# Macaron transformer block: half FFN, causal rotary attention, half FFN

A Trainium2 kernel in raw Bass, and a series of changes to it. Each change is traced through the code, then its result is given.

The kernel runs three phases, and each engine's program is ordered against the others by explicit semaphores. Phase a takes eight chunks of 512 tokens through layer norm, a half-weighted feed-forward and the rotary q, k and v projections, with q and k stored as three bf16 parts. Phase b takes 16 groups of four heads: 38 score items per group stream through the three banks of `s_ps` for the row maxima, which become three extra rows of `q_st`, and 12 units of scores are then exponentiated into a ring of three `probs` buffers and summed in `pv_ps`. Phase c projects the attention output and applies the second feed-forward. The first scores of phase b overlap the last chunk of phase a: the tensor engine interleaves `first_scores` with `qk` and `values`, and the vector engine reduces most of those scores in `beside`.

## The inputs

The reference program's inputs, by name, type and shape:

~~~text
L0_attn_x: float32 [4, 1024, 256]
L0_attn_Wq_sem: float32 [128, 256]
L0_attn_Wk_sem: float32 [128, 256]
L0_attn_Wq_geo: float32 [128, 256]
L0_attn_Wk_geo: float32 [128, 256]
L0_attn_Wv: float32 [256, 256]
L0_attn_Wo: float32 [256, 256]
L0_ffn_proj1: float32 [1024, 256]
L0_ffn_proj1_bias: float32 [1024]
L0_ffn_proj2: float32 [256, 1024]
L0_ffn_proj2_bias: float32 [256]
L0_ffn_gate_w: float32 [256, 8]
~~~

## The kernel

This version passes the check below. Parts that the changes do not touch are left out, as marked.

~~~python
from contextlib import ExitStack
import numpy as np
import concourse.bass as bass
from concourse import mybir
F32 = mybir.dt.float32
F32R = mybir.dt.float32r
BF16 = mybir.dt.bfloat16
ALU = mybir.AluOpType
ACT = mybir.ActivationFunctionType
AX = mybir.AxisListType
P = 128
B, S, D, HID, H = 4, 1024, 256, 1024, 16
DQ, DV = 16, 16
CH = 512
NCH = B * S // CH
CPB = S // CH
TT = CH // P
KT = D // P
MT = HID // P
GH = 4
HG = H // GH
NG = B * HG
QT = S // P
NPART = 3
Q_BLOCKS = (0, 0, 1, 1, 0, 2)
K_BLOCKS = (0, 1, 0, 1, 2, 0)
NB = len(Q_BLOCKS)
ROWS = NB * DQ
ROWS_M = ROWS + NPART
VW = 32
EPS = 1e-5
SCALE = 0.25
NEG = -3.0e38
RING = 3
PASSES = ((0, 0), (1, 0), (0, 1))
UNITS = [(c, j) for c in range(2) for j in range(4 * (c + 1))]
NU = len(UNITS)
def unit_span(c, j):
    q0 = max(CH * c, P * j)
    return q0, CH * (c + 1) - q0
DIAG = [u for u, (c, j) in enumerate(UNITS) if unit_span(c, j)[0] == P * j]
def score_items():
    items = []
    for i in range(QT):
        for part, k0 in enumerate(range(0, P * (i + 1), CH)):
            w = min(CH, P * (i + 1) - k0)
            per = min(GH, CH // w)
            items += [(i, part, tuple(range(h, h + per)), k0, w) for h in range(0, GH, per)]
    return items
ITEMS = score_items()
NI = len(ITEMS)
FIRST_HALF = sum(i < 4 for i, *_ in ITEMS)
STREAM = [("S", k) for k in range(NI)]
STREAM.insert(FIRST_HALF + 4, ("T0", 0))
STREAM.insert(3, ("T1", 0))
NS = len(STREAM)
BANKS = 3
assert NS % BANKS == RING % BANKS + 1
def spread_stream():
    widths = [unit_span(*unit)[1] for unit in UNITS]
    columns = []
    for u, w in enumerate(widths):
        masks = 2 * P if u in DIAG else 0
        columns += [2 * w + masks, 2 * w + masks, 5 * widths[u - 1]]
    total, done, steps, x = sum(columns), 0, [], 0
    for c in columns:
        done += c
        end = max(x, round(NS * done / total))
        steps.append(range(x, end))
        x = end
    assert x == NS
    return steps
STEPS = spread_stream()
class Programs:
    def __init__(self, sync, gpsimd, scalar, vector, tensor, **signals):
        self.sync, self.gpsimd, self.scalar, self.vector, self.tensor = sync, gpsimd, scalar, vector, tensor
        self.signals = signals
def wait(eng, sem, value):
    if not isinstance(value, int) or value > 0:
        eng.wait_ge(sem, value)
def hold(eng, sem, value, passed):
    if not isinstance(value, int) or value > 0:
        eng.wait_ge(sem, value)
        eng.sem_inc(passed, 1)
def macaron(nc, x, w1t, w2t, wqkt, wvt, wot, b1, b2, cos, sin, out):
    ctx = ExitStack()
    with ctx:
        sem = lambda name: ctx.enter_context(nc.semaphore(name))
        sb = lambda c, name, shape, dt=F32: c.enter_context(nc.sbuf_tensor(name, shape, dt))
        ps = lambda c, name, shape, dt=F32: c.enter_context(nc.psum_tensor(name, shape, dt))
        q_parts_d = nc.dram_tensor("q_parts_d", (B, NPART, H * DQ, S), BF16).ap()
        k_parts_d = nc.dram_tensor("k_parts_d", (B, NPART, H * DQ, S), BF16).ap()
        o_d = nc.dram_tensor("o_d", (NG * GH * VW, S), F32).ap()
# ... lines 94 to 108 left out
        with ExitStack() as cctx:
# ... lines 110 to 134 left out
            def _(dve):
                first_maxima, attention = b.vector(dve)
                a.vector(dve, first_maxima)
                attention()
                c.vector(dve)
            @block.tensor
            def _(pe):
                first_scores, attention = b.tensor(pe)
                early, rest = c.tensor(pe)
                a.tensor(pe, first_scores)
                attention(lambda: a.signals["all_done"](pe), early)
                rest()
def mm3(nc, out, w, acts, w_last, k, nk):
    for n, (pw, pa) in enumerate(PASSES):
        last = nc.tensor.matmul(out, w(pw), acts(pa), start=(k == 0 and n == 0),
                                stop=(k == nk - 1 and n == len(PASSES) - 1))
    return last
def phase_a(nc, sems, ctx, sb, ps, x, x1, v_all, weights_d, weights_kept, small_d, b1_sb, hb2, ident, neg_half,
            q_parts_d, k_parts_d):
    sem = lambda name: sems.enter_context(nc.semaphore(name))
    x_in = sb(ctx, "x_in", [P, TT, D])
    xt = [sb(ctx, "xt0", [P, 2, KT, CH], F32R)]
    NGB = 4
# ... lines 158 to 200 left out
    def first_free(eng):
# ... lines 202 to 204 left out
        eng.wait_ge(h_lo, MT * NCH)
    def all_done(eng):
        eng.wait_ge(y_done, TT * NCH)
        eng.wait_ge(x1_ready, TT * NCH)
# ... lines 209 to 214 left out
    def sync(sp, load_first):
        def load(t):
            wait(sp, xn_ready[0], TT * t)
            wait(sp, base_ready, TT * t)
            sp.dma_start(x_in[:], x_v[bass.ds(t, 1)].rearrange("o p a d -> (o p) a d")).then_inc(x_loaded, 16)
# ... lines 220 to 223 left out
                for jj in range(2):
                    d = dst[bass.ds(s // CPB, 1), 2 * (i % 2) + jj, :, :, bass.ds((s % CPB) * CH, CH)]
                    sp.dma_start(d.rearrange("o c n q -> (o c) n q"),
                                 parts[64 * jj:64 * jj + 64, i]).then_inc(stored[i], 16)
        for i in range(4):
            sp.sem_inc(stored[i], 32)
        load(0)
        for n, (src, _, _, _) in enumerate(weights):
            sp.dma_start(stage[n][:], src.rearrange("(k p) n -> p k n", p=P)).then_inc(w_loaded[n], 16)
            if n == 1:
                for dst, src in small:
                    sp.dma_start(dst, src).then_inc(small_loaded, 16)
        load(1)
        with sp.Fori(1, NCH - 1) as t:
            load(t + 1)
            store(t - 1)
        first_free(sp)
        for i in range(4):
            sp.wait_ge(stored[i], 32 * (CPB + 1))
# ... lines 243 to 245 left out
    def gpsimd(pool, constants, first_buffers):
# ... lines 247 to 251 left out
        def residual_base(t):
            hold(pool, x_loaded, 16 * (t + 1), pool_passed)
            for a in range(TT):
                nc.gpsimd.tensor_tensor(x1[:, bass.ds(TT * t + a, 1), :].rearrange("p o d -> p (o d)"),
                                        x_in[:, a], hb2[:], ALU.add).then_inc(base_ready, 1)
        nc.gpsimd.memset(ident[:], 0.0).then_inc(consts, 1)
        nc.gpsimd.memset(neg_half[:], -0.5).then_inc(consts, 1)
        pool.wait_ge(consts, 2)
        nc.gpsimd.affine_select(out=ident[:], in_=ident[:], compare_op=ALU.not_equal, fill=1.0,
                                base=0, pattern=[[-1, P]], channel_multiplier=1).then_inc(consts, 1)
        rstd_of(0, 0)
        pool.wait_ge(hb2_ready, 1)
        residual_base(0)
        constants()
# ... lines 266 to 277 left out
    def scalar(act):
# ... lines 279 to 282 left out
        def upper(t, m):
            act.wait_ge(gelu_done, MT * t + m + 1)
            nc.scalar.activation(h[:, 0, m], g[:, m % NGB], ACT.Copy).then_inc(h_hi, 1)
        def gelus(t, ms):
            for m in ms:
# ... lines 288 to 291 left out
        def xt_upper(n, t):
            for k in range(KT):
                act.wait_ge(xt_ps_ready[n], KT * t + k + 1)
                nc.scalar.activation(xt[n][:, 0, k], tr_ps[:, k], ACT.Copy).then_inc(xt_hi[n], 1)
        def qkv_parts(s):
            for i in range(4):
                act.wait_ge(stored[i], 32 * (s + 1))
                if i % 2 == 0:
                    act.wait_ge(qkv_done, 6 * s + i + 1)
                    src = qkv_ps[:, i % 2]
                else:
                    act.wait_ge(rope_step, 8 * s + 4 * (i // 2) + 4)
                    src = rot[:]
                nc.scalar.activation(parts[:, i, 0], src, ACT.Copy).then_inc(part0, 1)
                act.wait_ge(res_ready, 4 * s + i + 1)
                nc.scalar.activation(parts[:, i, 1], res[:, i % 2], ACT.Copy).then_inc(part1, 1)
            for n in range(2):
                act.wait_ge(qkv_done, 6 * s + 5 + n)
                dst = v_all[:, bass.ds(s // CPB, 1), :, bass.ds(s % CPB, 1), 2 * n:2 * n + 2, :]
                nc.scalar.activation(dst.rearrange("p o g e a c -> p (o g) (e a) c"),
                                     qkv_ps[:, n].rearrange("p (a g c) -> p g a c", a=2, g=HG),
                                     ACT.Copy).then_inc(v_evac, 1)
        def body(t, first=False, last=False):
            gelus(t, range(0, MT // 2))
            if not first:
                xt_upper(1, t - 1)
            gelus(t, range(MT // 2, MT))
            if not last:
                xt_upper(0, t + 1)
            if not first:
                qkv_parts(t - 1)
        def weight_upper(n):
            act.wait_ge(w_loaded[n], 16)
            nc.scalar.activation(weights[n][1][:, 0], stage[n][:], ACT.Copy).then_inc(w_hi, 1)
        act.sem_inc(v_evac, 2)
        weight_upper(0)
        xt_upper(0, 0)
        act.wait_ge(small_loaded, 16 * len(small))
        nc.scalar.activation(hb2[:], hb2[:], ACT.Copy, scale=0.5).then_inc(hb2_ready, 1)
        for n in range(1, len(weights)):
            weight_upper(n)
        act.wait_ge(w_lo, 2)
        body(0, first=True)
        with act.Fori(1, NCH - 1) as t:
            body(t)
        body(NCH - 1, last=True)
        xt_upper(1, NCH - 1)
        qkv_parts(NCH - 1)
    def vector(dve, first_maxima):
        def src_of(n, t, a):
            return x_in[:, a] if n == 0 else x1[:, bass.ds(TT * t + a, 1), :].rearrange("p o d -> p (o d)")
# ... lines 343 to 353 left out
        def ln_apply(n, t):
            if n == 0:
                wait(dve, xt_ps_ready[1], KT * (t - 1))
            else:
                dve.wait_ge(xt_ps_ready[0], KT * (t + 2) if not isinstance(t, int) else KT * min(t + 2, NCH))
            dve.wait_ge(rstd_ready[n], t + 1)
            for a in range(TT):
# ... lines 361 to 367 left out
        def xt_lower(n, t):
            for k in range(KT):
                dve.wait_ge(xt_hi[n], KT * t + k + 1)
                nc.vector.tensor_tensor(xt[n][:, 1, k], tr_ps[:, k], xt[n][:, 0, k].bitcast(F32),
                                        ALU.subtract).then_inc(xt_lo[n], 1)
# ... lines 373 to 376 left out
        def qkv_parts(s, beside=None):
            for i in range(4):
                if beside:
                    beside(i)
                if i % 2:
                    dve.wait_ge(qkv_done, 6 * s + i + 1)
                    at = bass.ds((s % CPB) * CH, CH)
                    step = 8 * s + 4 * (i // 2)
                    if i == 3:
                        dve.wait_ge(part2, 4 * s + 2)
                    nc.vector.tensor_tensor(rot[:], qkv_ps[:, 1], cos_sb[:, at], ALU.mult).then_inc(rope_step, 1)
                    nc.vector.tensor_tensor(res[0:64, 1], qkv_ps[64:128, 1], sin_sb[64:128, at], ALU.mult).then_inc(rope_step, 1)
                    nc.vector.tensor_tensor(res[64:128, 1], qkv_ps[0:64, 1], sin_sb[0:64, at], ALU.mult).then_inc(rope_step, 1)
                    dve.wait_ge(rope_step, step + 3)
                    nc.vector.tensor_tensor(rot[:], rot[:], res[:, 1], ALU.add).then_inc(rope_step, 1)
                dve.wait_ge(part0, 4 * s + i + 1)
                src = rot[:] if i % 2 else qkv_ps[:, 0]
                if i >= 2:
                    dve.wait_ge(part2, 4 * s + i - 1)
                nc.vector.tensor_tensor(res[:, i % 2], src, parts[:, i, 0], ALU.subtract).then_inc(res_ready, 1)
                if i:
                    part_two(s, i - 1)
            part_two(s, 3)
            dve.wait_ge(part2, 4 * s + 4)
        def residual(t):
            dve.wait_ge(base_ready, TT * (t + 1))
            for a in range(TT):
                dve.wait_ge(y_done, TT * t + 2 * (a // 2) + 2)
                place = x1[:, bass.ds(TT * t + a, 1), :].rearrange("p o d -> p (o d)")
                nc.vector.scalar_tensor_tensor(place, y_ps[:, a // 2, (a % 2) * D:(a % 2 + 1) * D], 0.5, place,
                                               ALU.mult, ALU.add).then_inc(x1_ready, 1)
        def body(t, first=False, last=False):
            h_lower(t, range(0, MT // 2))
            if not last:
                ln_stats(0, t + 1)
            if not first:
                xt_lower(1, t - 1)
            if not last:
                ln_apply(0, t + 1)
            h_lower(t, range(MT // 2, MT))
            if not last:
                xt_lower(0, t + 1)
            if not first:
                qkv_parts(t - 1)
            residual(t)
            ln_stats(1, t)
            if last:
                first_maxima(0)
                first_maxima(1)
            ln_apply(1, t)
# ... lines 427 to 433 left out
        xt_lower(0, 0)
        for n in range(1, len(weights)):
            weight_lower(n)
        dve.wait_ge(w_lo, len(weights))
        dve.wait_ge(small_loaded, 16 * len(small))
        body(0, first=True)
        with dve.Fori(1, NCH - 1) as t:
            body(t)
        body(NCH - 1, last=True)
        first_maxima(2)
        xt_lower(1, NCH - 1)
        def beside(i):
            for k in ((3, 4, 5), (6, 7), (8, 9), (10, 11))[i]:
                first_maxima(k)
        qkv_parts(NCH - 1, beside)
    def tensor(pe, first_scores):
        def transposes(n, t):
            pe.wait_ge(xn_ready[n], TT * (t + 1))
            if n == 0:
                wait(pe, xt_lo[1], KT * (t - 1))
            else:
                wait(pe, xt_lo[0], KT * (t + 2) if not isinstance(t, int) else KT * min(t + 2, NCH))
            for k in range(KT):
                for a in range(TT):
                    last = nc.tensor.transpose(tr_ps[:, k, P * a:P * (a + 1)], xn[:, a, P * k:P * (k + 1)], ident[:])
                last.then_inc(xt_ps_ready[n], 1)
        def ffn_up(t, ms):
# ... lines 461 to 467 left out
        def ffn_down(t, a):
            if a == 0:
                if isinstance(t, int) and t == 0:
                    pe.wait_ge(w_lo, len(weights))
                wait(pe, x1_ready, TT * t)
            for k in range(MT):
# ... lines 474 to 477 left out
            last.then_inc(y_done, 1)
        def qk(s, m):
            if m == 0:
                pe.wait_ge(xt_lo[1], KT * (s + 1))
            if m < 2:
                pe.wait_ge(v_evac, 2 * s + m + 1)
            else:
                pe.wait_ge(res_ready, 4 * s + m - 1)
            for k in range(KT):
                last = mm3(nc, qkv_ps[:, m % 2], lambda p: wqk[:, p, k, P * m:P * (m + 1)],
                           lambda p: xt[1][:, p, k], None, k, KT)
            last.then_inc(qkv_done, 1)
        def values(s, n):
            pe.wait_ge(res_ready, 4 * s + 3 + n)
            for a in range(2):
                for k in range(KT):
                    tile = 2 * n + a
                    last = mm3(nc, qkv_ps[:, n, a * D:(a + 1) * D],
                               lambda p: xt[1][:, p, k, P * tile:P * (tile + 1)],
                               lambda p: wv[:, p, k], None, k, KT)
            last.then_inc(qkv_done, 1)
        def body(t, first=False, last=False):
            ffn_up(t, range(0, MT // 2))
            if not first:
                transposes(1, t - 1)
            ffn_up(t, range(MT // 2, MT))
            if not last:
                transposes(0, t + 1)
            for a in range(TT):
                if not first:
                    if a == 0:
                        qk(t - 1, 0)
                        qk(t - 1, 1)
                    elif a < 3:
                        qk(t - 1, a + 1)
                    else:
                        values(t - 1, 0)
                ffn_down(t, a)
            if not first:
                values(t - 1, 1)
        pe.wait_ge(consts, 3)
        transposes(0, 0)
        pe.wait_ge(w_lo, 1)
        body(0, first=True)
        with pe.Fori(1, NCH - 1) as t:
            body(t)
        body(NCH - 1, last=True)
        pe.wait_ge(gelu_done, MT * NCH)
        pe.wait_ge(x1_ready, TT * NCH)
        for k in range(3):
            first_scores(k)
        transposes(1, NCH - 1)
        first_scores(3)
        first_scores(4)
        first_scores(5)
        qk(NCH - 1, 0)
        first_scores(6)
        qk(NCH - 1, 1)
        first_scores(7)
        qk(NCH - 1, 2)
        first_scores(8)
        first_scores(9)
        qk(NCH - 1, 3)
        first_scores(10)
        first_scores(11)
        values(NCH - 1, 0)
        first_scores(12)
        values(NCH - 1, 1)
    return Programs(sync, gpsimd, scalar, vector, tensor, all_done=all_done)
FIRST = 12
def phase_b_small(nc, ctx, sb):
    ident_bf = sb(ctx, "ident_bf", [P, P], BF16)
    mask_bf = sb(ctx, "mask_bf", [P, P], BF16)
    mask_t_bf = sb(ctx, "mask_t_bf", [P, P], BF16)
    nmax = [sb(ctx, f"nmax{n}", [P, GH, 4]) for n in range(2)]
    pmax = sb(ctx, "pmax", [P, GH, 4, 2])
    n_res = [sb(ctx, f"n_res{n}", [P, GH, 4]) for n in range(2)]
    n_part = [sb(ctx, f"n_part{n}", [P, NPART, GH, 4], BF16) for n in range(2)]
    n_row = [sb(ctx, f"n_row{n}", [NPART * GH * 4, P], BF16) for n in range(2)]
    return ident_bf, mask_bf, mask_t_bf, nmax, pmax, n_res, n_part, n_row
def phase_b(nc, sems, ctx, sb, ps, small, v_all, q_parts_d, k_parts_d, o_d):
    sem = lambda name: sems.enter_context(nc.semaphore(name))
    q_st, k_st, va, probs = [], [], [], []
    for n in range(RING):
        q_st.append(sb(ctx, f"q_st{n}", [P, 2, GH, CH], BF16))
        k_st.append(sb(ctx, f"k_st{n}", [P, GH, S], BF16))
        va.append(sb(ctx, f"va{n}", [P, QT, GH, VW]))
        if n == 0:
            probs = [sb(ctx, f"probs{m}", [P, GH, CH]) for m in range(RING)]
    ident_bf, mask_bf, mask_t_bf, nmax, pmax, n_res, n_part, n_row = small
    o_sb = [sb(ctx, f"o_sb{n}", [P, CH]) for n in range(2)]
    st_ps = [ps(ctx, f"st_ps{n}", [P, 2, CH]) for n in range(2)]
    s_ps = ps(ctx, "s_ps", [P, BANKS, CH])
    pv_ps = ps(ctx, "pv_ps", [P, CH])
    loaded = [sem(f"stack_loaded{n}") for n in range(RING)]
    consts, ones_rows, va_ready = sem("b_consts"), sem("ones_rows"), sem("va_ready")
    s_done, max_done, nmax1_ready = sem("s_done"), sem("max_done"), sem("nmax1_ready")
    nt_done, n_row_ready, split_step = sem("nt_done"), sem("n_row_ready"), sem("split_step")
    m_rows = [sem(f"m_rows{n}") for n in range(2)]
    st_done, exp_done, pv_done = (sem(n) for n in ("st_done", "exp_done", "pv_done"))
    o_ready, pool_passed = sem("o_ready"), sem("b_pool_passed")
    o_stored = [sem(f"o_stored{n}") for n in range(2)]
    NCONST = 6
    PER_LOAD = 16 * 3 * NB
    qs_v = q_parts_d.rearrange("b n (e h r) q -> b n e r h q", h=GH, r=DQ)
    ks_v = k_parts_d.rearrange("b n (e h r) q -> b n e r h q", h=GH, r=DQ)
    o_v = o_d.rearrange("(g p) q -> g p q", p=P)
    v_v = v_all[:].rearrange("p b g c a w -> p (b g) (c a) w")
    def groups(eng, body):
        body(0, 0)
        with eng.Fori(0, (NG - 1) // RING - 1) as i:
            for r in range(1, RING + 1):
                body(RING * i + r, r % RING)
        for g in range(NG - RING, NG):
            body(g, g % RING)
    def is_last(g):
        return isinstance(g, int) and g == NG - 1
    def sync(sp):
        def load(g, r):
            for n in range(NB):
                rows = slice(DQ * n, DQ * (n + 1))
                src = ks_v[bass.ds(g // HG, 1), K_BLOCKS[n], bass.ds(g % HG, 1)]
                sp.dma_start(k_st[r][rows], src.rearrange("o e r h q -> (o e r) h q")).then_inc(loaded[r], 16)
                for half in range(2):
                    src = qs_v[bass.ds(g // HG, 1), Q_BLOCKS[n], bass.ds(g % HG, 1), :, :, CH * half:CH * (half + 1)]
                    sp.dma_start(q_st[r][rows, half], src.rearrange("o e r h q -> (o e r) h q")).then_inc(loaded[r], 16)
        def max_rows(half, g, r):
            sp.wait_ge(n_row_ready, 2 * g + half + 1)
            sp.dma_start(q_st[r][ROWS:ROWS_M, half].rearrange("p h (t q) -> p (h t) q", q=P),
                         n_row[half][:]).then_inc(m_rows[half], 16)
        def store(c, g):
            sp.wait_ge(o_ready, 2 * g + c + 1)
            sp.dma_start(o_v[bass.ds(g, 1), :, CH * c:CH * (c + 1)].rearrange("o p q -> (o p) q"),
                         o_sb[c][:]).then_inc(o_stored[c], 16)
        def body(g, r, steps):
            max_rows(1, g, r)
            if not isinstance(g, int) or g + 2 < NG:
                sp.wait_ge(st_done, 2 * NU * g + 1)
                load(g + 2, (r + 2) % RING)
            if isinstance(g, int) and g in steps:
                sp.wait_ge(st_done, 2 * NU * g + 1)
                steps[g]()
            if not isinstance(g, int) or g + 1 < NG:
                max_rows(0, g + 1, (r + 1) % RING)
            store(0, g)
            store(1, g)
        def main(steps):
            load(1, 1)
            max_rows(0, 0, 0)
            groups(sp, lambda g, r: body(g, r, steps))
            for c in range(2):
                sp.wait_ge(o_stored[c], 16 * NG)
        return lambda: load(0, 0), main
    def gpsimd(pool):
        def constants():
            nc.gpsimd.memset(ident_bf[:], 0.0).then_inc(consts, 1)
            nc.gpsimd.memset(mask_bf[:], 0.0).then_inc(consts, 1)
            nc.gpsimd.memset(mask_t_bf[:], 0.0).then_inc(consts, 1)
            pool.wait_ge(consts, 3)
            nc.gpsimd.affine_select(out=mask_t_bf[:], in_=mask_t_bf[:], compare_op=ALU.is_ge, fill=NEG, base=0,
                                    pattern=[[1, P]], channel_multiplier=-1).then_inc(consts, 1)
            nc.gpsimd.affine_select(out=ident_bf[:], in_=ident_bf[:], compare_op=ALU.not_equal, fill=1.0, base=0,
                                    pattern=[[-1, P]], channel_multiplier=1).then_inc(consts, 1)
            nc.gpsimd.affine_select(out=mask_bf[:], in_=mask_bf[:], compare_op=ALU.is_ge, fill=NEG, base=0,
                                    pattern=[[-1, P]], channel_multiplier=1).then_inc(consts, 1)
        def ones(r):
            nc.gpsimd.memset(k_st[r][ROWS:ROWS_M], 1.0).then_inc(ones_rows, 1)
            pool.wait_ge(ones_rows, 2 * r + 1)
            nc.gpsimd.memset(va[r][:, :, :, DV:VW], 1.0).then_inc(ones_rows, 1)
            hold(pool, ones_rows, 2 * r + 2, pool_passed)
        def values(g, r):
            nc.gpsimd.tensor_copy(va[r][:, :, :, 0:DV],
                                  v_v[:, bass.ds(g, 1), :, :].rearrange("p o j (h d) -> p (o j) h d", h=GH)
                                  ).then_inc(va_ready, 1)
        def split(half, g):
            k = 2 * g + half
            wait(pool, nt_done, k - 1)
            if half == 0:
                hold(pool, max_done, NI * g + FIRST_HALF, pool_passed)
            else:
                hold(pool, nmax1_ready, g + 1, pool_passed)
            nc.gpsimd.tensor_copy(n_part[half][:, 0], nmax[half][:]).then_inc(split_step, 1)
            pool.wait_ge(split_step, 4 * k + 1)
            nc.gpsimd.tensor_tensor(n_res[half][:], nmax[half][:], n_part[half][:, 0], ALU.subtract).then_inc(split_step, 1)
            hold(pool, split_step, 4 * k + 2, pool_passed)
            nc.gpsimd.tensor_copy(n_part[half][:, 1], n_res[half][:]).then_inc(split_step, 1)
            pool.wait_ge(split_step, 4 * k + 3)
            nc.gpsimd.tensor_tensor(n_part[half][:, 2], n_res[half][:], n_part[half][:, 1], ALU.subtract).then_inc(split_step, 1)
        def body(g, r):
            split(1, g)
            if not is_last(g):
                values(g + 1, (r + 1) % RING)
                split(0, g + 1)
        def first_buffers():
            ones(0)
            values(0, 0)
        def main():
            pool.wait_ge(split_step, 4)
            ones(1)
            ones(2)
            groups(pool, body)
        return constants, first_buffers, lambda: split(0, 0), main
    def vector(dve):
        def maxima(g, k, r):
            i, part, heads, _, w = ITEMS[k]
            dve.wait_ge(s_done, NI * g + k + 1)
            bank = (r + STREAM.index(("S", k))) % BANKS
            src = s_ps[:, bank, 0:w * len(heads)].rearrange("p (h k) -> p h k", k=w)
            h0, h1 = heads[0], heads[-1] + 1
            if i < 4:
                nc.vector.tensor_reduce(nmax[0][:, h0:h1, i], src, axis=AX.X, op=ALU.max, negate=True).then_inc(max_done, 1)
            else:
                nc.vector.tensor_reduce(pmax[:, h0:h1, i - 4, part], src, axis=AX.X, op=ALU.max).then_inc(max_done, 1)
        def all_maxima(g, r, first=0):
            for k in range(first, NI):
                maxima(g, k, r)
            dve.wait_ge(max_done, NI * (g + 1))
            nc.vector.tensor_reduce(nmax[1][:], pmax[:], axis=AX.X, op=ALU.max, negate=True).then_inc(nmax1_ready, 1)
        def body(g, r):
            if not is_last(g):
                all_maxima(g + 1, (r + 1) % RING)
        def main():
            all_maxima(0, 0, FIRST)
            groups(dve, body)
        return lambda k: maxima(0, k, 0), main
    def scalar(act, steps):
        def row(half, g, r):
            bank = (r + STREAM.index((f"T{half}", 0))) % BANKS
            act.wait_ge(nt_done, 2 * g + half + 1)
            wait(act, m_rows[half], 16 * g)
            nc.scalar.activation(n_row[half][:], s_ps[0:NPART * GH * 4, bank, 0:P], ACT.Copy).then_inc(n_row_ready, 1)
        def exps(g, u, r):
            _, w = unit_span(*UNITS[u])
            for hp in range(2):
                act.wait_ge(st_done, 2 * (NU * g + u) + hp + 1)
                if hp == 0:
                    wait(act, pv_done, NU * g + u - RING + 1)
                nc.scalar.activation(probs[u % RING][:, 2 * hp:2 * hp + 2, 0:w], st_ps[hp][:, :, 0:w], ACT.Exp,
                                     scale=SCALE).then_inc(exp_done, 1)
                if (u, hp) == T_AT[1]:
                    row(1, g, (r + 1) % RING)
                if (u, hp) == T_AT[0] and not is_last(g):
                    row(0, g + 1, (r + 1) % RING)
        def evacuate(c, g):
            last_unit = 3 if c == 0 else NU - 1
            act.wait_ge(pv_done, NU * g + last_unit + 1)
            wait(act, o_stored[c], 16 * g)
            nc.scalar.activation(o_sb[c][:], pv_ps[:], ACT.Copy).then_inc(o_ready, 1)
        def body(g, r):
            for u in range(NU):
                exps(g, u, r)
                if is_last(g) and u in steps:
                    steps[u]()
                if u == 4:
                    evacuate(0, g)
                if u == 0 and not (isinstance(g, int) and g == 0):
                    evacuate(1, g - 1)
            if is_last(g):
                evacuate(1, g)
        row(0, 0, 0)
        groups(act, body)
    def tensor(pe):
        def slot_free(g, x):
            if isinstance(g, int) and g == NG:
                return
            y = x - BANKS
            g, y = (g, y) if y >= 0 else (g - 1, y + NS)
# ... lines 745 to 753 left out
        def stream(g, x, r):
            kind, k = STREAM[x]
            bank = (r + x) % BANKS
            slot_free(g, x)
            if kind == "S":
                _, _, heads, k0, w = ITEMS[k]
                i = ITEMS[k][0]
                for n, hd in enumerate(heads):
                    o = s_ps[:, bank, n * w:(n + 1) * w]
                    diagonal = k0 + w == P * (i + 1)
                    last = nc.tensor.matmul(o, q_st[r][0:ROWS, i // 4, hd, P * (i % 4):P * (i % 4 + 1)],
                                            k_st[r][0:ROWS, hd, k0:k0 + w], start=True, stop=not diagonal)
                    if diagonal:
                        last = nc.tensor.matmul(o[:, w - P:w], ident_bf[:], mask_bf[:], start=False, stop=True)
                last.then_inc(s_done, 1)
                return
            half = int(kind[1])
            pe.wait_ge(split_step, 8 * g + 4 if kind == "T0" else 8 * g)
            nc.tensor.matmul(s_ps[0:NPART * GH * 4, bank, 0:P], n_part[half][:].rearrange("p n h t -> p (n h t)"),
                             ident_bf[:], start=True, stop=True).then_inc(nt_done, 1)
        def scores(g, u, hp, r):
            c, j = UNITS[u]
            q0, w = unit_span(c, j)
            if j == 0 and hp == 0:
                pe.wait_ge(m_rows[c], 16 * (g + 1))
            wait(pe, exp_done, 2 * (NU * g + u) + hp - 1)
            for n in range(2):
                hd = 2 * hp + n
                last = nc.tensor.matmul(st_ps[hp][:, n, 0:w], k_st[r][0:ROWS_M, hd, P * j:P * (j + 1)],
                                        q_st[r][0:ROWS_M, c, hd, q0 - CH * c:q0 - CH * c + w],
                                        start=True, stop=u not in DIAG)
                if u in DIAG:
                    last = nc.tensor.matmul(st_ps[hp][:, n, 0:P], ident_bf[:], mask_t_bf[:], start=False, stop=True)
            last.then_inc(st_done, 1)
        def sums(g, u, r):
            c, j = UNITS[u]
            q0, w = unit_span(c, j)
            pe.wait_ge(exp_done, 2 * (NU * g + u) + 2)
            if j == 0:
                wait(pe, o_ready, 2 * g + c)
                if c == 0:
                    pe.wait_ge(va_ready, g + 1)
            for hd in range(GH):
                last = nc.tensor.matmul(pv_ps[VW * hd:VW * (hd + 1), q0 - CH * c:q0 - CH * c + w],
                                        va[r][:, j, hd, :], probs[u % RING][:, hd, 0:w],
                                        start=j == 0, stop=j == 4 * (c + 1) - 1)
            last.then_inc(pv_done, 1)
        def body(g, r, steps):
            nxt = (r + 1) % RING
            def stream_step(u, n):
                for x in STEPS[3 * u + n]:
                    if x == 0 and not is_last(g):
                        pe.wait_ge(loaded[nxt], PER_LOAD * ((g + 1) // RING + 1))
                    if not is_last(g) or STREAM[x][0] == "T1":
                        stream(g + 1, x, nxt)
            for u in range(NU):
                scores(g, u, 0, r)
                stream_step(u, 0)
                scores(g, u, 1, r)
                stream_step(u, 1)
                if u:
                    sums(g, u - 1, r)
                elif not (isinstance(g, int) and g == 0):
                    sums(g - 1, NU - 1, (r - 1) % RING)
                stream_step(u, 2)
                if is_last(g) and u in steps:
                    steps[u]()
            if is_last(g):
                sums(g, NU - 1, r)
        def first_scores(k):
            if k == 0:
                pe.wait_ge(consts, NCONST)
                pe.wait_ge(loaded[0], PER_LOAD)
            stream(0, STREAM.index(("S", k)), 0)
        def main(banks_free, steps):
            for x in range(STREAM.index(("S", FIRST)) + 1, NS):
                stream(0, x, 0)
            banks_free()
            pe.wait_ge(ones_rows, 2 * RING)
            groups(pe, lambda g, r: body(g, r, steps))
        return first_scores, main
    return Programs(sync, gpsimd, scalar, vector, tensor, o_stored=o_stored, o_ready=o_ready, n_row_ready=n_row_ready)
T_AT = {n: next((k // 3, min(k % 3, 1)) for k in range(3 * NU) if STREAM.index((f"T{n}", 0)) in STEPS[k])
        for n in range(2)}
def phase_c(nc, sems, ctx, sb, ps, b, x1, w1, w2, wo, b1_sb, hb2, ident, neg_half, o_d, out):
    sem = lambda name: sems.enter_context(nc.semaphore(name))
    h = sb(ctx, "c_h", [P, 2, MT, CH], F32R)
    NGB = 4
# ... lines 842 to 868 left out
    def sync(sp):
        def load(t):
            wait(sp, att_ready, t)
            for k in range(KT):
                for s, dst in ((0, num), (1, den)):
                    src = o_v[bass.ds(t // CPB, 1), k, s, :, :, bass.ds((t % CPB) * CH, CH)]
                    sp.dma_start(dst[:, k, :], src.rearrange("o e r q -> (o e) r q")).then_inc(o_loaded, 16)
        def store(t):
            sp.wait_ge(y_ready, TT * (t + 1))
            sp.dma_start(out_v[bass.ds(t, 1)].rearrange("o p a d -> (o p) a d"), y[:]).then_inc(y_stored, 16)
        def early(t):
            sp.wait_ge(b.signals["o_stored"][t], 16 * HG)
            load(t)
        def main():
            load(2)
            store(0)
            with sp.Fori(1, NCH - 2) as t:
                load(t + 2)
                store(t)
            store(NCH - 2)
            store(NCH - 1)
            sp.wait_ge(y_stored, 16 * NCH)
        return {NG - 2: lambda: early(0), NG - 1: lambda: early(1)}, main
    def gpsimd(pool):
# ... lines 893 to 897 left out
        def residual_base(t):
            hold(pool, xn_ready, TT * (t + 1), pool_passed)
            for a in range(TT):
                place = x1[:, bass.ds(TT * t + a, 1), :].rearrange("p o d -> p (o d)")
                nc.gpsimd.tensor_tensor(place, place, hb2[:], ALU.add).then_inc(base_ready, 1)
        norm(0)
        residual_base(0)
# ... lines 905 to 909 left out
    def scalar(act):
# ... lines 911 to 914 left out
        def upper(t, m):
            act.wait_ge(gelu_done, MT * t + m + 1)
            nc.scalar.activation(h[:, 0, m], g[:, m % NGB], ACT.Copy).then_inc(h_hi, 1)
        def gelus(t, ms):
            for m in ms:
# ... lines 920 to 923 left out
        def xt_upper(t):
            for k in range(KT):
                act.wait_ge(xt_ps_ready, KT * t + k + 1)
                nc.scalar.activation(xt[:, 0, k], tr_ps[:, k], ACT.Copy).then_inc(xt_hi, 1)
        def att_upper(t):
            act.wait_ge(att_ready, t + 1)
            wait(act, wo_done, TT * t)
            nc.scalar.activation(att_p[:, 0], att[:], ACT.Copy).then_inc(att_hi, 1)
        def body(t, nxt=True, second=True):
            gelus(t, range(MT // 2))
            gelus(t, range(MT // 2, MT))
            if nxt:
                xt_upper(t + 1)
            if second:
                att_upper(t + 2)
        def main():
            att_upper(1)
            xt_upper(0)
            body(0)
            with act.Fori(1, NCH - 2) as t:
                body(t)
            body(NCH - 2, second=False)
            body(NCH - 1, nxt=False, second=False)
        return {4: lambda: att_upper(0)}, main
    def vector(dve):
        def x1_tile(t, a):
            return x1[:, bass.ds(TT * t + a, 1), :].rearrange("p o d -> p (o d)")
# ... lines 951 to 984 left out
        def xt_lower(t):
            for k in range(KT):
                dve.wait_ge(xt_hi, KT * t + k + 1)
                nc.vector.tensor_tensor(xt[:, 1, k], tr_ps[:, k], xt[:, 0, k].bitcast(F32),
                                        ALU.subtract).then_inc(xt_lo, 1)
        def residual(t):
            dve.wait_ge(base_ready, TT * (t + 1))
            wait(dve, y_stored, 16 * t)
            for a in range(TT):
                dve.wait_ge(y_done, TT * t + 2 * (a // 2) + 2)
                nc.vector.scalar_tensor_tensor(y[:, a], y_ps[:, a // 2, (a % 2) * D:(a % 2 + 1) * D], 0.5,
                                               x1_tile(t, a), ALU.mult, ALU.add).then_inc(y_ready, 1)
        def body(t, nxt=True, second=True):
            h_lower(t, range(1))
            if nxt:
                residual_attention(t + 1)
                statistics(t + 1)
            h_lower(t, range(1, MT // 2))
            if nxt:
                normalize(t + 1)
            h_lower(t, range(MT // 2, MT))
            if nxt:
                xt_lower(t + 1)
            if second:
                attention_rows(t + 2)
                att_lower(t + 2)
            residual(t)
# ... lines 1012 to 1023 left out
        body(NCH - 1, nxt=False, second=False)
    def tensor(pe):
        def project(t, tiles=range(TT)):
            if isinstance(t, int) and t == 0:
                pe.wait_ge(b.signals["n_row_ready"], 2 * NG)
            pe.wait_ge(att_lo, t + 1)
            wait(pe, x2_ready, TT * t)
            for a in tiles:
                for k in range(KT):
                    last = mm3(nc, wo_ps[:, a // 2, (a % 2) * D:(a % 2 + 1) * D],
                               lambda p: att_p[:, p, k, P * a:P * (a + 1)], lambda p: wo[:, p, k], None, k, KT)
                last.then_inc(wo_done, 1)
        def transposes(t):
            pe.wait_ge(xn_ready, TT * (t + 1))
            for k in range(KT):
                for a in range(TT):
                    last = nc.tensor.transpose(tr_ps[:, k, P * a:P * (a + 1)], xn[:, a, P * k:P * (k + 1)], ident[:])
                last.then_inc(xt_ps_ready, 1)
        def ffn_up(t, ms):
            pe.wait_ge(xt_lo, KT * (t + 1))
            for m in ms:
                wait(pe, gelu_done, MT * t + m - 1)
                for k in range(KT):
                    last = mm3(nc, hid_ps[:, m % 2], lambda p: w1[:, p, k, P * m:P * (m + 1)],
                               lambda p: xt[:, p, k], None, k, KT)
                last.then_inc(hid_done, 1)
        def ffn_down(t):
            wait(pe, y_ready, TT * t)
            for a in range(TT):
                for k in range(MT):
                    if a == 0:
                        pe.wait_ge(h_lo, MT * t + k + 1)
                    last = mm3(nc, y_ps[:, a // 2, (a % 2) * D:(a % 2 + 1) * D],
                               lambda p: h[:, p, k, P * a:P * (a + 1)], lambda p: w2[:, p, k], None, k, MT)
                last.then_inc(y_done, 1)
        def body(t, nxt=True, projected=False):
            ffn_up(t, range(2))
            if nxt and not projected:
                project(t + 1)
            ffn_up(t, range(2, MT))
            if nxt:
                transposes(t + 1)
            ffn_down(t)
        def main():
            pe.wait_ge(b.signals["o_ready"], 2 * NG)
            transposes(0)
            project(1)
            body(0, projected=True)
            with pe.Fori(1, NCH - 1) as t:
                body(t)
            body(NCH - 1, nxt=False)
        return {5 + a: lambda a=a: project(0, [a]) for a in range(TT)}, main
# ... lines 1076 to 1082 left out
def kernel(**inputs):
# ... lines 1084 to 1086 left out
    def rows(w):
        return w.reshape(H, 2, 4, D).transpose(1, 0, 2, 3).reshape(P, D)
# ... lines 1089 to 1098 left out
    args = [nc.dram_tensor(k, v.shape, mybir.dt.from_np(v.dtype), kind="ExternalInput").ap() for k, v in arrays.items()]
    args.append(nc.dram_tensor("out_0", (B * S, D), F32, kind="ExternalOutput").ap())
# ... lines 1101 to 1104 left out
~~~

## The check

Each version is built for the chip and then run in the instruction-level simulator with its race detector on. The run must end, and the outputs must be finite and agree with the reference within bounds. A version can fail by a data race (a PSUM bank conflict among them), a semaphore race, a deadlock, NaN or inf, wrong values, a read of memory that it has not written, or a refusal by the build. The simulator fills memory that was never written with NaN and refuses most reads of bytes that still belong to an earlier tile.

## Change 1, to the kernel above

~~~diff
--- before.py
+++ after.py
@@ -142,7 +142,8 @@
                 first_scores, attention = b.tensor(pe)
                 early, rest = c.tensor(pe)
                 a.tensor(pe, first_scores)
-                attention(lambda: a.signals["all_done"](pe), early)
+                a.signals["all_done"](pe)
+                attention(early)
                 rest()
 def mm3(nc, out, w, acts, w_last, k, nk):
     for n, (pw, pa) in enumerate(PASSES):
@@ -230,7 +231,7 @@
         load(0)
         for n, (src, _, _, _) in enumerate(weights):
             sp.dma_start(stage[n][:], src.rearrange("(k p) n -> p k n", p=P)).then_inc(w_loaded[n], 16)
-            if n == 1:
+            if n == 0:
                 for dst, src in small:
                     sp.dma_start(dst, src).then_inc(small_loaded, 16)
         load(1)
@@ -324,10 +325,10 @@
             act.wait_ge(w_loaded[n], 16)
             nc.scalar.activation(weights[n][1][:, 0], stage[n][:], ACT.Copy).then_inc(w_hi, 1)
         act.sem_inc(v_evac, 2)
+        act.wait_ge(small_loaded, 16 * len(small))
+        nc.scalar.activation(hb2[:], hb2[:], ACT.Copy, scale=0.5).then_inc(hb2_ready, 1)
         weight_upper(0)
         xt_upper(0, 0)
-        act.wait_ge(small_loaded, 16 * len(small))
-        nc.scalar.activation(hb2[:], hb2[:], ACT.Copy, scale=0.5).then_inc(hb2_ready, 1)
         for n in range(1, len(weights)):
             weight_upper(n)
         act.wait_ge(w_lo, 2)
@@ -529,22 +530,19 @@
         transposes(1, NCH - 1)
         first_scores(3)
         first_scores(4)
+        qk(NCH - 1, 0)
+        qk(NCH - 1, 1)
         first_scores(5)
-        qk(NCH - 1, 0)
         first_scores(6)
-        qk(NCH - 1, 1)
+        qk(NCH - 1, 2)
         first_scores(7)
-        qk(NCH - 1, 2)
         first_scores(8)
+        qk(NCH - 1, 3)
         first_scores(9)
-        qk(NCH - 1, 3)
-        first_scores(10)
-        first_scores(11)
-        values(NCH - 1, 0)
-        first_scores(12)
-        values(NCH - 1, 1)
+        for n in range(2):
+            values(NCH - 1, n)
     return Programs(sync, gpsimd, scalar, vector, tensor, all_done=all_done)
-FIRST = 12
+FIRST = 9
 def phase_b_small(nc, ctx, sb):
     ident_bf = sb(ctx, "ident_bf", [P, P], BF16)
     mask_bf = sb(ctx, "mask_bf", [P, P], BF16)
@@ -672,7 +670,6 @@
             ones(0)
             values(0, 0)
         def main():
-            pool.wait_ge(split_step, 4)
             ones(1)
             ones(2)
             groups(pool, body)
@@ -825,10 +822,9 @@
                 pe.wait_ge(consts, NCONST)
                 pe.wait_ge(loaded[0], PER_LOAD)
             stream(0, STREAM.index(("S", k)), 0)
-        def main(banks_free, steps):
+        def main(steps):
             for x in range(STREAM.index(("S", FIRST)) + 1, NS):
                 stream(0, x, 0)
-            banks_free()
             pe.wait_ge(ones_rows, 2 * RING)
             groups(pe, lambda g, r: body(g, r, steps))
         return first_scores, main
~~~

The change reorders the last `first_scores`, `qk` and `values`, sets `FIRST` to 9, moves `all_done` and the small loads earlier, and drops a `split_step` wait. Two things are to be checked: whether the remaining `gpsimd` waits order `split(0, 0)` before all that relies on it, and whether every score that `beside` reduces is issued before a tensor wait that depends on that reduction, each item being counted once in `max_done`.

The last instruction of `split(0, 0)` writes `n_part[0][:, 2]` and lifts `split_step` to 4. The tensor engine's T0 still waits for that 4. The memset of `ones(1)` on partitions 96 to 98 has lost its wait on that count, so it may overlap the last write of `split(0, 0)`. The two write different tensors, and the hold for `max_done` ≥ 11 in `split(0, 0)` stands ahead of both.

`beside` still reduces items 3 to 5, 6 and 7, 8 and 9, then 10 and 11 ahead of step 3's own work. The tensor program issues items 0 to 9, then both `values` calls; item 10 now comes only in `main`. At step 3 `first_maxima(10)` waits for `s_done` ≥ 11, with 10 issued. The step's `rope_step` and its subtraction, which lifts `res_ready` from 31 to 32, stand behind that wait.

`values(NCH - 1, 1)` waits for `res_ready` ≥ 4·7 + 3 + 1 = 32. Vector waits for tensor and tensor for vector, while the scalar engine awaits `rope_step` ≥ 64. `max_done` stops at 10, so neither the Pool overlap nor the second reduction of items 9 to 11 from `FIRST` = 9 is reached.

Verdict: it deadlocks.

Result: the version deadlocked.

~~~text
DeadlockException: Deadlock detected!
simulate(): machine quiescent with 43 timeline(s) still parked — deadlock:
  core 0 I-1426: parked on SemWait { wait: SyncWait { sync_type: semaphore, id: 126, ant_name: Some("rope_step"), wait_mode: sem_ge_imm, wait_value: Some(64), wait_reg: None }, receive_overhead_ns: 8 }
  core 0 I-1428: parked on DeviceAcquire { device: Engine { engine: Activation, component: WAIT_STAGE }, role: OTHER, parts: DeviceParts { mask: 65535, mode: 0 } }
  core 0 I-1430: parked on DeviceAcquire { device: Engine { engine: Activation, component: WAIT_STAGE }, role: OTHER, parts: DeviceParts { mask: 65535, mode: 0 } }
  core 0 I-1432: parked on DeviceAcquire { device: Engine { engine: Activation, component: WAIT_STAGE }, role: OTHER, parts: DeviceParts { mask: 65535, mode: 0 } }
[cut]
~~~

## Change 2, to the kernel above

~~~diff
--- before.py
+++ after.py
@@ -142,7 +142,8 @@
                 first_scores, attention = b.tensor(pe)
                 early, rest = c.tensor(pe)
                 a.tensor(pe, first_scores)
-                attention(lambda: a.signals["all_done"](pe), early)
+                a.signals["all_done"](pe)
+                attention(early)
                 rest()
 def mm3(nc, out, w, acts, w_last, k, nk):
     for n, (pw, pa) in enumerate(PASSES):
@@ -230,7 +231,7 @@
         load(0)
         for n, (src, _, _, _) in enumerate(weights):
             sp.dma_start(stage[n][:], src.rearrange("(k p) n -> p k n", p=P)).then_inc(w_loaded[n], 16)
-            if n == 1:
+            if n == 0:
                 for dst, src in small:
                     sp.dma_start(dst, src).then_inc(small_loaded, 16)
         load(1)
@@ -324,10 +325,10 @@
             act.wait_ge(w_loaded[n], 16)
             nc.scalar.activation(weights[n][1][:, 0], stage[n][:], ACT.Copy).then_inc(w_hi, 1)
         act.sem_inc(v_evac, 2)
+        act.wait_ge(small_loaded, 16 * len(small))
+        nc.scalar.activation(hb2[:], hb2[:], ACT.Copy, scale=0.5).then_inc(hb2_ready, 1)
         weight_upper(0)
         xt_upper(0, 0)
-        act.wait_ge(small_loaded, 16 * len(small))
-        nc.scalar.activation(hb2[:], hb2[:], ACT.Copy, scale=0.5).then_inc(hb2_ready, 1)
         for n in range(1, len(weights)):
             weight_upper(n)
         act.wait_ge(w_lo, 2)
@@ -443,8 +444,9 @@
         first_maxima(2)
         xt_lower(1, NCH - 1)
         def beside(i):
-            for k in ((3, 4, 5), (6, 7), (8, 9), (10, 11))[i]:
-                first_maxima(k)
+            if i:
+                first_maxima(2 * i + 1)
+                first_maxima(2 * i + 2)
         qkv_parts(NCH - 1, beside)
     def tensor(pe, first_scores):
         def transposes(n, t):
@@ -529,22 +531,19 @@
         transposes(1, NCH - 1)
         first_scores(3)
         first_scores(4)
+        qk(NCH - 1, 0)
+        qk(NCH - 1, 1)
         first_scores(5)
-        qk(NCH - 1, 0)
         first_scores(6)
-        qk(NCH - 1, 1)
+        qk(NCH - 1, 2)
         first_scores(7)
-        qk(NCH - 1, 2)
         first_scores(8)
+        qk(NCH - 1, 3)
         first_scores(9)
-        qk(NCH - 1, 3)
-        first_scores(10)
-        first_scores(11)
-        values(NCH - 1, 0)
-        first_scores(12)
-        values(NCH - 1, 1)
+        for n in range(2):
+            values(NCH - 1, n)
     return Programs(sync, gpsimd, scalar, vector, tensor, all_done=all_done)
-FIRST = 12
+FIRST = 9
 def phase_b_small(nc, ctx, sb):
     ident_bf = sb(ctx, "ident_bf", [P, P], BF16)
     mask_bf = sb(ctx, "mask_bf", [P, P], BF16)
@@ -825,10 +824,9 @@
                 pe.wait_ge(consts, NCONST)
                 pe.wait_ge(loaded[0], PER_LOAD)
             stream(0, STREAM.index(("S", k)), 0)
-        def main(banks_free, steps):
+        def main(steps):
             for x in range(STREAM.index(("S", FIRST)) + 1, NS):
                 stream(0, x, 0)
-            banks_free()
             pe.wait_ge(ones_rows, 2 * RING)
             groups(pe, lambda g, r: body(g, r, steps))
         return first_scores, main
~~~

The change reorders the last `first_scores`, `qk` and `values`, sets `FIRST` to 9, shortens `beside` to match, and moves `all_done` and the small loads earlier. Two things are to be checked: whether `beside` and `all_maxima` reduce each item once, after a score the tensor engine can issue by then, and whether the waits of `all_done` can be met before `main` streams the remaining scores.

The vector program reduces items 0 to 2 before `qkv_parts(NCH - 1, beside)`, 3 to 8 inside it, and 9 to 37 from `FIRST`: 38 increments, each item once. `beside(1)` needs `s_done` ≥ 5, and items 0 to 4 precede `qk(NCH - 1, 0)`. `beside(2)` needs 7; item 6 takes the bank of item 3, reduced in `beside(1)`. `beside(3)` needs 9; items 7 and 8 take the banks of items 4 and 5, reduced by the end of `beside(2)`, and precede `qk(NCH - 1, 3)`. `values(NCH - 1, 1)` needs `res_ready` ≥ 32, which step 3 gives with no score past item 8; item 9, ahead of both `values` calls, takes the bank of item 6, reduced in `beside(2)`.

`all_done` prints waits for 32 of `y_done` and 32 of `x1_ready`. The tensor engine already passed the latter before `first_scores(0)`, and `residual` adds those only after `y_done`. By then every phase-a tensor instruction is issued, so the vector tail finishes without `main`, which resumes at position 11, item 10. The small loads stand on the sync queue with no wait in front, so the scalar engine's earlier `small_loaded` wait is met.

Verdict: it passes the check.

Result: the version passed the check.

## Change 3, on top of change 2

~~~diff
--- before.py
+++ after.py
@@ -444,9 +444,8 @@
         first_maxima(2)
         xt_lower(1, NCH - 1)
         def beside(i):
-            if i:
-                first_maxima(2 * i + 1)
-                first_maxima(2 * i + 2)
+            for k in ((3, 4, 5), (6, 7), (8, 9), (10, 11))[i]:
+                first_maxima(k)
         qkv_parts(NCH - 1, beside)
     def tensor(pe, first_scores):
         def transposes(n, t):
~~~

The change makes `beside` call `first_maxima` for items 3 to 11 over its four steps, in place of items 3 to 8 over three. Two things are to be checked: whether the items of `beside` and those of `all_maxima` from `FIRST` meet without gap or overlap, and whether each score `beside` waits for on `s_done` is issued before any tensor wait that needs the vector engine past that point.

`beside` now covers items 3 to 11, while `FIRST` is 9 and `all_maxima(0, 0, FIRST)` covers 9 to 37. Items 9, 10 and 11 lie in both ranges, which makes 41 increments of `max_done` for 38 items. That overlap is a fault of its own, but the vector engine has to leave `qkv_parts` before the second reductions begin.

The tensor program issues item 5 after `qk(NCH - 1, 1)`, items 7 and 8 before `qk(NCH - 1, 3)`, and item 9 before the two `values` calls. Those serve `beside(0)`, `beside(1)` and `beside(2)`, whose highest counts are `s_done` ≥ 6, 8 and 10. `beside(3)` opens with item 10 and waits for `s_done` ≥ 11, but item 10 is issued only in `main`, after `values(NCH - 1, 1)`.

That call waits for `res_ready` ≥ 4·7 + 3 + 1 = 32. Steps 0 to 2 have brought it to 31, and the 32nd comes from step 3's subtraction, behind `beside(3)` on the vector engine. The vector engine waits for a score the tensor engine has not reached, and the tensor engine waits for the vector engine. The scalar engine stands too, awaiting `rope_step` ≥ 64 from the same step.

Verdict: it deadlocks.

Result: the version deadlocked.

~~~text
DeadlockException: Deadlock detected!
simulate(): machine quiescent with 43 timeline(s) still parked — deadlock:
  core 0 I-1427: parked on SemWait { wait: SyncWait { sync_type: semaphore, id: 126, ant_name: Some("rope_step"), wait_mode: sem_ge_imm, wait_value: Some(64), wait_reg: None }, receive_overhead_ns: 8 }
  core 0 I-1429: parked on DeviceAcquire { device: Engine { engine: Activation, component: WAIT_STAGE }, role: OTHER, parts: DeviceParts { mask: 65535, mode: 0 } }
  core 0 I-1431: parked on DeviceAcquire { device: Engine { engine: Activation, component: WAIT_STAGE }, role: OTHER, parts: DeviceParts { mask: 65535, mode: 0 } }
  core 0 I-1433: parked on DeviceAcquire { device: Engine { engine: Activation, component: WAIT_STAGE }, role: OTHER, parts: DeviceParts { mask: 65535, mode: 0 } }
[cut]
~~~

## Change 4, to the kernel above

~~~diff
--- before.py
+++ after.py
@@ -575,9 +575,9 @@
     nt_done, n_row_ready, split_step = sem("nt_done"), sem("n_row_ready"), sem("split_step")
     m_rows = [sem(f"m_rows{n}") for n in range(2)]
     st_done, exp_done, pv_done = (sem(n) for n in ("st_done", "exp_done", "pv_done"))
-    o_ready, pool_passed = sem("o_ready"), sem("b_pool_passed")
+    o_ready, cleared, pool_passed = sem("o_ready"), sem("cleared"), sem("b_pool_passed")
     o_stored = [sem(f"o_stored{n}") for n in range(2)]
-    NCONST = 6
+    NCONST = 4
     PER_LOAD = 16 * 3 * NB
     qs_v = q_parts_d.rearrange("b n (e h r) q -> b n e r h q", h=GH, r=DQ)
     ks_v = k_parts_d.rearrange("b n (e h r) q -> b n e r h q", h=GH, r=DQ)
@@ -632,10 +632,7 @@
         def constants():
             nc.gpsimd.memset(ident_bf[:], 0.0).then_inc(consts, 1)
             nc.gpsimd.memset(mask_bf[:], 0.0).then_inc(consts, 1)
-            nc.gpsimd.memset(mask_t_bf[:], 0.0).then_inc(consts, 1)
-            pool.wait_ge(consts, 3)
-            nc.gpsimd.affine_select(out=mask_t_bf[:], in_=mask_t_bf[:], compare_op=ALU.is_ge, fill=NEG, base=0,
-                                    pattern=[[1, P]], channel_multiplier=-1).then_inc(consts, 1)
+            pool.wait_ge(consts, 2)
             nc.gpsimd.affine_select(out=ident_bf[:], in_=ident_bf[:], compare_op=ALU.not_equal, fill=1.0, base=0,
                                     pattern=[[-1, P]], channel_multiplier=1).then_inc(consts, 1)
             nc.gpsimd.affine_select(out=mask_bf[:], in_=mask_bf[:], compare_op=ALU.is_ge, fill=NEG, base=0,
@@ -789,6 +786,8 @@
             c, j = UNITS[u]
             q0, w = unit_span(c, j)
             pe.wait_ge(exp_done, 2 * (NU * g + u) + 2)
+            if u in DIAG:
+                pe.wait_ge(cleared, len(DIAG) * g + DIAG.index(u) + 1)
             if j == 0:
                 wait(pe, o_ready, 2 * g + c)
                 if c == 0:
~~~

The change removes the `gpsimd` instructions that fill `mask_t_bf`, lowers `NCONST` to 4, and adds a semaphore `cleared` that `sums` awaits on the `DIAG` units. Two things are to be checked: whether `mask_t_bf` holds written values wherever `scores` reads it, and whether some engine increments `cleared` to each count that `sums` awaits.

`mask_t_bf` is still allocated in `phase_b_small`, and `scores` still reads it: for `u in DIAG` the second matmul takes `ident_bf[:]` and `mask_t_bf[:]`. Its writers were the memset and the `affine_select` in `constants`, and the diff deletes both. What stays there is two memsets and two selects on `ident_bf` and `mask_bf`, four increments of `consts`. `NCONST` = 4 matches that count, so the tensor engine's gate opens with nothing said about `mask_t_bf`.

`cleared` is new in this diff, which adds the semaphore and the wait in `sums` but no increment. `sums(0, 0, 0)` would wait for `cleared` ≥ 1 and stay there, a second fault.

The order in `body` settles which is met first. Unit 0 is in `DIAG`, since `unit_span(0, 0)` starts at 0 = P·0. At u = 0 the tensor engine issues `scores(g, 0, 0, r)`, whose first head already runs the mask matmul. `sums` of unit 0 comes only at u = 1, after that unit's scores. The matmul into `st_ps[0]` therefore reads `mask_t_bf` with no byte of it written, before any wait on `cleared`.

Verdict: it reads memory that it has not written, or goes out of bounds.

Result: the version read memory that it had not written, or went out of bounds.

~~~text
RuntimeError: Attempt to read data for sbuf tensor mask_t_bf (id: 17) accessed memory that's uninitialized
~~~
